# A change to a kernel

A Trainium2 kernel in Tile for eight cores. Each change is traced through the code before it is run; then its result is given, and at the end why.

## The inputs

From the reference program:

~~~python
kernel_name = 'mk_adj_ffn_d1_adj_r2_843f15'
~~~

The reference program's inputs, by name, type and shape, before any split over the cores:

~~~text
x: bfloat16 [128, 128, 384]
adj: bfloat16 [128, 128, 128]
L0_gnn_Wq: bfloat16 [384, 384]
L0_gnn_Wk: bfloat16 [384, 384]
L0_gnn_Wv: bfloat16 [384, 384]
L0_gnn_bv: bfloat16 [384]
L0_gnn_Wo: bfloat16 [384, 384]
L0_gnn_bo: bfloat16 [384]
L0_ffn_Wqk: bfloat16 [384, 768]
L0_ffn_bqk: bfloat16 [768]
L0_ffn_Wv: bfloat16 [3, 384, 128]
L0_ffn_bv: bfloat16 [3, 128]
L0_ffn_conv_w: bfloat16 [128, 1, 3]
L0_ffn_conv_b: bfloat16 [128]
L0_ffn_glob: bfloat16 [4, 128]
L0_ffn_pos_bias: bfloat16 [64, 64]
L0_ffn_Wg1: bfloat16 [384, 32]
L0_ffn_bg1: bfloat16 [32]
L0_ffn_Wg2: bfloat16 [32, 3]
L0_ffn_bg2: bfloat16 [3]
L0_ffn_Wp: bfloat16 [384, 384]
L0_ffn_bp: bfloat16 [384]
~~~

## The kernel

This version passes the check below.

~~~python
import math
import concourse.tile as tile
from concourse import mybir, bass
from concourse.masks import make_identity
from concourse.libnrt import logical_to_physical_core_id, PhysicalAddress, get_dma_mask_from_physical
BF = mybir.dt.bfloat16
F32 = mybir.dt.float32
AF = mybir.ActivationFunctionType
ALU = mybir.AluOpType
AX = mybir.AxisListType
ET = mybir.EngineType
NB = 16
GB = 4
NG = NB // GB
C = 384
NCH = 3
H = 12
def input_shard_spec():
    return {"x": (("core_a", "core_b", "hbm"), None, None), "adj": (("core_a", "core_b", "hbm"), None, None)}
def kernel(tc, ins, outs):
    nc = tc.nc
    x, adj = ins["x"], ins["adj"]
    out = outs[0]
    pe, dve, act, pool = nc.tensor, nc.vector, nc.scalar, nc.gpsimd
    s_gnn = float(C) ** -0.5
    s_ffn = 1.0 / math.sqrt(128.0)
    with tc.sbuf_pool(name="const", bufs=1) as cp, tc.sbuf_pool(name="work", bufs=2) as wp, \
            tc.psum_pool(name="ps", bufs=1) as pp:
        def att_bank(dt=F32, name="att"):
            return pp.tile([128, 512], F32, name=name, tag="att", bufs=4)
        def gen_bank(dt=F32):
            if dt == F32:
                return pp.tile([128, 512], F32, name="gen", tag="gen", bufs=4)
            return pp.tile([128, 1024], BF, name="genb", tag="gen", bufs=4)
        xs = []
        for g in range(NG):
            t = cp.tile([128, GB, C], BF, name=f"x{g}")
            xs.append(t)
        ad = []
        for g in range(NG):
            ad.append(cp.tile([128, GB, 128], BF, name=f"adj{g}"))
        raw = {}
        mine = [cp.tile([128, GB, C], BF, name=f"mine{i}") for i in range(NG)]
        for b in range(GB):
            nc.sync.dma_start(out=xs[0][:, b, :], in_=x[b])
        for n, eng in (("Wq", nc.scalar), ("Wk", nc.sync), ("Wv", nc.scalar), ("Wo", nc.sync)):
            raw[n] = mine[len(raw)]
            eng.dma_start(out=raw[n][:, 0:NCH, :], in_=ins["L0_gnn_" + n][:, :].rearrange("(c p) f -> p c f", p=128))
        nc.sync.dma_start(out=ad[0][:], in_=adj[0:GB].rearrange("b p f -> p b f"))
        bvb = cp.tile([128, H, 33], BF, name="bvb")
        pool.memset(bvb[:], 1.0)
        bv2b = cp.tile([128, 3 * 129 + 33], BF, name="bv2b")
        pool.memset(bv2b[:], 1.0)
        wv2 = cp.tile([128, NCH, 3 * 129 + 33], BF, name="wv2")
        pool.memset(wv2[:], 0.0)
        def bcast(ap1d):
            return ap1d.partition_broadcast(128)
        nc.scalar.dma_start(out=bvb[:, :, 0:32], in_=bcast(ins["L0_gnn_bv"][:].rearrange("(h d) -> h d", d=32)))
        bob = cp.tile([128, C], BF, name="bob")
        nc.scalar.dma_start(out=bob[:], in_=bcast(ins["L0_gnn_bo"][:]))
        brow = cp.tile([128, C], BF, name="brow")
        pool.memset(brow[:], 0.0)
        nc.scalar.dma_start(out=brow[0:1, :], in_=ins["L0_ffn_bqk"][0:C].unsqueeze(0))
        cb = cp.tile([128, 1], BF, name="cb")
        nc.scalar.dma_start(out=cb[:], in_=ins["L0_ffn_conv_b"][:].unsqueeze(1))
        cw = cp.tile([128, 3], BF, name="cw")
        nc.scalar.dma_start(out=cw[:], in_=ins["L0_ffn_conv_w"][:, :, :].rearrange("p a b -> p (a b)"))
        wqk = cp.tile([128, NCH, 2 * C], BF, name="wqk")
        nc.sync.dma_start(out=wqk[:], in_=ins["L0_ffn_Wqk"][:, :].rearrange("(c p) f -> p c f", p=128))
        for e in range(3):
            nc.scalar.dma_start(out=wv2[:, :, 129 * e:129 * e + 128],
                                in_=ins["L0_ffn_Wv"][e].rearrange("(c p) f -> p c f", p=128))
            nc.scalar.dma_start(out=bv2b[:, 129 * e:129 * e + 128], in_=bcast(ins["L0_ffn_bv"][e]))
        nc.scalar.dma_start(out=wv2[:, :, 387:419], in_=ins["L0_ffn_Wg1"][:, :].rearrange("(c p) f -> p c f", p=128))
        nc.scalar.dma_start(out=bv2b[:, 387:419], in_=bcast(ins["L0_ffn_bg1"][:]))
        wpj = cp.tile([128, NCH, C], BF, name="wpj")
        nc.sync.dma_start(out=wpj[:], in_=ins["L0_ffn_Wp"][:, :].rearrange("(c p) f -> p c f", p=128))
        bpb = cp.tile([128, C], BF, name="bpb")
        nc.scalar.dma_start(out=bpb[:], in_=bcast(ins["L0_ffn_bp"][:]))
        wg2 = cp.tile([128, 32, 3], BF, name="wg2")
        nc.scalar.dma_start(out=wg2[:], in_=bcast(ins["L0_ffn_Wg2"][:, :]))
        bg2 = cp.tile([128, 3], BF, name="bg2")
        nc.scalar.dma_start(out=bg2[:], in_=bcast(ins["L0_ffn_bg2"][:]))
        for g in range(1, NG):
            nc.sync.dma_start(out=xs[g][:], in_=x[GB * g:GB * g + GB].rearrange("b p f -> p b f"))
            nc.sync.dma_start(out=ad[g][:], in_=adj[GB * g:GB * g + GB].rearrange("b p f -> p b f"))
        ident = cp.tile([128, 128], BF, name="ident")
        make_identity(nc, ident[:])
        idv = ident[:, 0:128].rearrange("p (g r) -> p r g", g=4)
        selc = cp.tile([128, 3], F32, name="selc")
        dve.tensor_reduce(out=selc[:], in_=idv[:, 0:3, :], axis=AX.X, op=ALU.max)
        sel = cp.tile([128, 3, 128], BF, name="sel")
        dve.tensor_copy(out=sel[:], in_=selc[:].unsqueeze(2).to_broadcast([128, 3, 128]))
        mk = cp.tile([128, 128], F32, name="mk")
        mkT = cp.tile([128, 128], BF, name="mkT")
        zero = cp.tile([128, 128], BF, name="zero")
        pool.memset(zero[:], 0.0)
        pool.affine_select(out=mk[:], in_=zero[:], pattern=[[-1, 128]], compare_op=ALU.is_ge, fill=-1e30,
                           base=0, channel_multiplier=1)
        pool.affine_select(out=mkT[:], in_=zero[:], pattern=[[1, 128]], compare_op=ALU.is_ge, fill=-1e30,
                           base=0, channel_multiplier=-1)
        nhalf = cp.tile([128, 1], F32, name="nhalf")
        pool.memset(nhalf[:], -0.5)
        wT = {}
        for n in ("Wq", "Wk", "Wv", "Wo"):
            if n == "Wv":
                wT[n] = cp.tile([128, NCH, H, 33], BF, name="T" + n)
                pool.memset(wT[n][:], 0.0)
            else:
                wT[n] = cp.tile([128, NCH, C], BF, name="T" + n)
            for c in range(NCH):
                ps = gen_bank(BF)
                for o in range(NCH):
                    pe.transpose(ps[:, o * 128:(o + 1) * 128], raw[n][:, o, c * 128:(c + 1) * 128], ident[:])
                if n == "Wv":
                    act.activation(out=wT[n][:, c, :, 0:32], in_=ps[:, 0:C].rearrange("p (h d) -> p h d", d=32), func=AF.Copy)
                else:
                    dve.tensor_copy(out=wT[n][:, c, :], in_=ps[:, 0:C])
        cws = cp.tile([128, 3], F32, name="cws")
        dve.tensor_copy(out=cws[:], in_=cw[:])
        cbs = cp.tile([128, 1], F32, name="cbs")
        dve.tensor_scalar(out=cbs[:], in0=cb[:], scalar1=s_ffn, scalar2=None, op0=ALU.mult)
        e0 = cp.tile([128, 128], BF, name="e0")
        pool.memset(e0[:], 0.0)
        pool.memset(e0[0:1, :], 1.0)
        wg2t = cp.tile([128, 3, 33], F32, name="wg2t")
        dve.tensor_copy(out=wg2t[:, :, 0:32], in_=wg2[:].rearrange("p d e -> p e d"))
        dve.tensor_copy(out=wg2t[:, :, 32], in_=bg2[:])
        tie = cp.tile([128, 3], F32, name="tie")
        for e in range(3):
            pool.memset(tie[:, e:e + 1], 1.0 - e * 2.0 ** -22)
        negm = [cp.tile([128, 4, 32], BF, name=f"negm{i}") for i in range(2)]
        for t in negm:
            pool.memset(t[:], 0.0)
        qp = [cp.tile([128, 3, 130], BF, name=f"qp{i}") for i in range(3)]
        for t in qp:
            pool.memset(t[:], 0.0)
        gat = [nc.dram_tensor(f"gat{i}", [7, GB, 128, C], BF) for i in range(NG)]
        state = {}
        def norm_coef(mv, tag):
            ve = wp.tile([128, 1], F32, name="ve" + tag, bufs=3)
            pool.tensor_scalar(out=ve[:], in0=mv[:, 1:2], scalar1=1e-5, scalar2=None, op0=ALU.add)
            rs = wp.tile([128, 1], F32, name="rs" + tag, bufs=3)
            pool.tensor_tensor(out=rs[:], in0=ve[:], in1=nhalf[:], op=ALU.pow)
            nb = wp.tile([128, 1], F32, name="nb" + tag, bufs=3)
            pool.tensor_scalar(out=nb[:], in0=mv[:, 0:1], scalar1=rs[:], scalar2=-1.0, op0=ALU.mult, op1=ALU.mult)
            return rs, nb
        def stats(src, tag):
            st = wp.tile([128, 6], F32, name="st" + tag, bufs=3)
            dve.bn_stats(out=st[:], in_=src)
            mv = wp.tile([128, 2], F32, name="mv" + tag, bufs=3)
            dve.bn_aggr(out=mv[:], in_=st[:])
            return mv
        def transpose3(src, tag):
            ps = gen_bank(BF)
            for c in range(NCH):
                pe.transpose(ps[:, c * 128:(c + 1) * 128], src[:, c * 128:(c + 1) * 128], ident[:])
            xT = wp.tile([128, NCH, 128], BF, name="xT" + tag, bufs=2)
            act.activation(out=xT[:].rearrange("p c t -> p (c t)"), in_=ps[:, 0:C], func=AF.Copy)
            return xT
        def st_a(t):
            g, b = divmod(t, GB)
            xt = xs[g][:, b, :]
            rs, nb = norm_coef(stats(xt, "a"), "a")
            xn = wp.tile([128, C], BF, name="xna", bufs=2)
            pool.tensor_scalar(out=xn[:], in0=xt, scalar1=rs[:], scalar2=nb[:], op0=ALU.mult, op1=ALU.add)
            xT = transpose3(xn[:], "a")
            xb = wp.tile([128, C], F32, name="xb", bufs=3)
            pool.tensor_tensor(out=xb[:], in0=xt, in1=bob[:], op=ALU.add)
            qk = []
            for n, sc in (("Wq", 0.5 * s_gnn), ("Wk", 1.0)):
                ps = gen_bank()
                for o in range(NCH):
                    for c in range(NCH):
                        pe.matmul(ps[:, o * 128:(o + 1) * 128], lhsT=wT[n][:, c, o * 128:(o + 1) * 128], rhs=xT[:, c, :],
                                  start=c == 0, stop=c == NCH - 1)
                dst = wp.tile([128, NCH, 128], BF, name="T" + n, bufs=3)
                act.activation(out=dst[:].rearrange("p c t -> p (c t)"), in_=ps[:, 0:C], func=AF.Copy, scale=sc)
                qk.append(dst)
            ps = gen_bank()
            for c in range(NCH):
                pe.matmul(ps[:, 0:396], lhsT=xT[:, c, :], rhs=wT["Wv"][:, c].rearrange("p h d -> p (h d)"),
                          start=c == 0, stop=c == NCH - 1)
            va = wp.tile([128, H, 33], BF, name="va", bufs=3)
            dve.tensor_tensor(out=va[:].rearrange("p h d -> p (h d)"), in0=ps[:, 0:396],
                              in1=bvb[:].rearrange("p h d -> p (h d)"), op=ALU.add)
            state["a", t] = (qk[0], qk[1], va, xb)
        def st_b(t):
            g, b = divmod(t, GB)
            qT, kT, va, xb = state["a", t]
            S = [att_bank() for _ in range(4)]
            for c in range(NCH):
                for r in range(4):
                    pe.matmul(S[r][:, c * 128:(c + 1) * 128], lhsT=qT[32 * r:32 * r + 32, c, :],
                              rhs=kT[32 * r:32 * r + 32, c, :], start=True, stop=True)
            ng = negm[t % 2]
            m = wp.tile([128, 4, 3], F32, name="m", bufs=3)
            junk = wp.tile([128, H, 128], BF, name="junk", bufs=2)
            for r in range(4):
                for c in range(NCH):
                    dve.tensor_tensor_reduce(out=junk[:, 3 * r + c, :], in0=S[r][:, c * 128:(c + 1) * 128],
                                             in1=ad[g][:, b, :], scale=1.0, scalar=-3e38,
                                             op0=ALU.add, op1=ALU.max, accum_out=m[:, r, c:c + 1])
            dve.tensor_scalar(out=ng[:, :, 0:3], in0=m[:], scalar1=-1.0, scalar2=None, op0=ALU.mult)
            mz = wp.tile([128, 4, 3], F32, name="mz", bufs=3)
            pool.tensor_scalar(out=mz[:], in0=m[:], scalar1=0.0, scalar2=None, op0=ALU.is_equal)
            pm = gen_bank(BF)
            pe.transpose(pm[:, 0:128], ng[:].rearrange("p r c -> p (r c)"), ident[:])
            mT = wp.tile([128, 128], BF, name="mT", bufs=2)
            act.activation(out=mT[:], in_=pm[:, 0:128], func=AF.Copy)
            state["b", t] = (mT, mz)
        def st_c(t):
            g, b = divmod(t, GB)
            qT, kT, va, xb = state.pop(("a", t))
            mT, mz = state.pop(("b", t))
            pT = wp.tile([128, 4, 3, 128], BF, name="pT", bufs=2)
            Ts = []
            for r in range(4):
                T = att_bank()
                Ts.append(T)
                pe.matmul(T[:, 0:C].rearrange("p (c t) -> p c t", c=NCH), lhsT=ad[g][:, b, :],
                          rhs=ident[:].unsqueeze(1).to_broadcast([128, 3, 128]), start=True, stop=False)
            for c in range(NCH):
                for r in range(4):
                    rows = slice(32 * r, 32 * r + 32)
                    pe.matmul(Ts[r][:, c * 128:(c + 1) * 128], lhsT=kT[rows, c, :], rhs=qT[rows, c, :],
                              start=False, stop=False)
            for c in range(NCH):
                for r in range(4):
                    rows = slice(32 * r, 32 * r + 32)
                    pe.matmul(Ts[r][:, c * 128:(c + 1) * 128], lhsT=sel[rows, c, :], rhs=mT[rows, :],
                              start=False, stop=c == 2)
            for r in range(4):
                act.activation(out=pT[:, r].rearrange("p c t -> p (c t)"), in_=Ts[r][:, 0:C], func=AF.Exp, scale=2.0)
            yb = gen_bank()
            yv = yb[:, 0:396].rearrange("p (h d) -> p h d", d=33)
            for h in range(H):
                pe.matmul(yb[:, 33 * h:33 * h + 33], lhsT=pT[:, h % 4, h // 4, :], rhs=va[:, h, :],
                          start=True, stop=True)
            keep = wp.tile([128, 3, 4], F32, name="keep", bufs=2)
            sums = yv[:, :, 32].rearrange("p (c r) -> p c r", r=4)
            dve.scalar_tensor_tensor(out=keep[:], in0=sums, scalar=128.0, in1=mz[:].rearrange("p r c -> p c r"),
                                     op0=ALU.not_equal, op1=ALU.is_ge)
            rc = wp.tile([128, 3, 4], F32, name="rc", bufs=2)
            dve.reciprocal(out=rc[:], in_=sums)
            dve.tensor_tensor(out=rc[:], in0=rc[:], in1=keep[:], op=ALU.mult)
            y = wp.tile([128, H, 32], BF, name="y", bufs=2)
            dve.tensor_tensor(out=y[:], in0=yv[:, :, 0:32],
                              in1=rc[:].rearrange("p c r -> p (c r)").unsqueeze(2).to_broadcast([128, H, 32]), op=ALU.mult)
            yT = transpose3(y[:].rearrange("p h d -> p (h d)"), "y")
            po = gen_bank()
            for c in range(NCH):
                pe.matmul(po[:, 0:C], lhsT=yT[:, c, :], rhs=wT["Wo"][:, c, :], start=c == 0, stop=c == NCH - 1)
            x1 = wp.tile([128, C], BF, name="x1", bufs=4)
            dve.tensor_tensor(out=x1[:], in0=po[:, 0:C], in1=xb[:], op=ALU.add)
            state["x1", t] = x1
        def st_d(t):
            x1 = state["x1", t]
            rs, nb = norm_coef(stats(x1[:], "b"), "b")
            xb = wp.tile([128, C], F32, name="xb2", bufs=3)
            pool.tensor_tensor(out=xb[:], in0=x1[:], in1=bpb[:], op=ALU.add)
            xn = wp.tile([128, C], BF, name="xnb", bufs=2)
            dve.tensor_scalar(out=xn[:], in0=x1[:], scalar1=rs[:], scalar2=nb[:], op0=ALU.mult, op1=ALU.add)
            xT = transpose3(xn[:], "b")
            q2 = qp[t % 3]
            ps = gen_bank()
            for o in range(NCH):
                oc = slice(o * 128, (o + 1) * 128)
                for c in range(NCH):
                    pe.matmul(ps[:, oc], lhsT=wqk[:, c, oc], rhs=xT[:, c, :], start=c == 0, stop=False)
                pe.matmul(ps[:, oc], lhsT=brow[:, oc], rhs=e0[:], start=False, stop=True)
            act.activation(out=q2[:, :, 1:129], in_=ps[:, 0:C].rearrange("p (c t) -> p c t", c=NCH),
                           func=AF.Copy, scale=s_ffn)
            ps = gen_bank()
            for o in range(NCH):
                for c in range(NCH):
                    pe.matmul(ps[:, o * 128:(o + 1) * 128], lhsT=wqk[:, c, C + o * 128:C + (o + 1) * 128], rhs=xT[:, c, :],
                              start=c == 0, stop=c == NCH - 1)
            k2 = wp.tile([128, NCH, 128], BF, name="k2", bufs=3)
            act.activation(out=k2[:].rearrange("p c t -> p (c t)"), in_=ps[:, 0:C], func=AF.Copy)
            ca = wp.tile([128, 128], F32, name="ca", bufs=2)
            dve.tensor_scalar(out=ca[:], in0=q2[:, 0, 0:128], scalar1=cws[:, 0:1], scalar2=cbs[:, 0:1],
                              op0=ALU.mult, op1=ALU.add)
            dve.scalar_tensor_tensor(out=ca[:], in0=q2[:, 0, 1:129], scalar=cws[:, 1:2], in1=ca[:], op0=ALU.mult, op1=ALU.add)
            qc = wp.tile([128, 128], BF, name="qc", bufs=3)
            dve.scalar_tensor_tensor(out=qc[:], in0=q2[:, 0, 2:130], scalar=cws[:, 2:3], in1=ca[:], op0=ALU.mult, op1=ALU.add)
            ps = gen_bank()
            for c in range(NCH):
                pe.matmul(ps[:, 0:420], lhsT=xT[:, c, :], rhs=wv2[:, c, :], start=c == 0, stop=c == NCH - 1)
            v2 = wp.tile([128, 387], BF, name="v2", bufs=3)
            dve.tensor_tensor(out=v2[:], in0=ps[:, 0:387], in1=bv2b[:, 0:387], op=ALU.add)
            g1 = wp.tile([128, 33], F32, name="g1", bufs=2)
            dve.tensor_tensor(out=g1[:], in0=ps[:, 387:420], in1=bv2b[:, 387:420], op=ALU.add)
            gm = wp.tile([128, 3, 33], F32, name="gm", bufs=2)
            dve.scalar_tensor_tensor(out=gm[:], in0=g1[:].unsqueeze(1).to_broadcast([128, 3, 33]), scalar=0.0,
                                     in1=wg2t[:], op0=ALU.max, op1=ALU.mult)
            L = wp.tile([128, 3], F32, name="L", bufs=2)
            dve.tensor_reduce(out=L[:], in_=gm[:], axis=AX.X, op=ALU.add)
            v = {k: wp.tile([128, 1], F32, name="g_" + k, bufs=2) for k in ("nmx", "s", "r", "nr", "mn", "sw", "rw")}
            dve.tensor_reduce(out=v["nmx"][:], in_=L[:], axis=AX.X, op=ALU.max, negate=True)
            E = wp.tile([128, 3], F32, name="E", bufs=2)
            act.activation(out=E[:], in_=L[:], func=AF.Exp, bias=v["nmx"][:], accum_out=v["s"][:])
            dve.reciprocal(out=v["r"][:], in_=v["s"][:])
            pool.tensor_scalar(out=v["nr"][:], in0=v["r"][:], scalar1=-1.0, scalar2=None, op0=ALU.mult)
            W = wp.tile([128, 3], F32, name="W", bufs=2)
            act.activation(out=W[:], in_=E[:], func=AF.Exp, scale=v["r"][:], bias=v["nr"][:])
            key = wp.tile([128, 3], F32, name="key", bufs=2)
            dve.scalar_tensor_tensor(out=key[:], in0=E[:], scalar=1e-37, in1=tie[:], op0=ALU.max, op1=ALU.mult)
            dve.tensor_reduce(out=v["mn"][:], in_=key[:], axis=AX.X, op=ALU.min)
            W2 = wp.tile([128, 3], F32, name="W2", bufs=3)
            dve.scalar_tensor_tensor(out=W2[:], in0=key[:], scalar=v["mn"][:], in1=W[:], op0=ALU.is_gt, op1=ALU.mult)
            dve.tensor_reduce(out=v["sw"][:], in_=W2[:], axis=AX.X, op=ALU.add)
            dve.reciprocal(out=v["rw"][:], in_=v["sw"][:])
            W3 = wp.tile([128, 3], F32, name="W3", bufs=3)
            dve.tensor_scalar(out=W3[:], in0=W2[:], scalar1=v["rw"][:], scalar2=None, op0=ALU.mult)
            state["d", t] = (q2, qc, k2, v2, W3, xb)
        def st_e(t):
            g, b = divmod(t, GB)
            q2, qc, k2, v2, W3, xb = state.pop(("d", t))
            qe = [qc[:], q2[:, 1, 1:129], q2[:, 2, 1:129]]
            S = gen_bank()
            for e in range(3):
                pe.matmul(S[:, e * 128:(e + 1) * 128], lhsT=qe[e], rhs=k2[:, e, :], start=True, stop=True)
            m = wp.tile([128, 3], F32, name="m2", bufs=2)
            junk = wp.tile([128, 3, 128], BF, name="junk2", bufs=2)
            for e in range(3):
                dve.tensor_tensor_reduce(out=junk[:, e, :], in0=S[:, e * 128:(e + 1) * 128], in1=mk[:], scale=1.0,
                                         scalar=-3e38, op0=ALU.add, op1=ALU.max, accum_out=m[:, e:e + 1])
            ng = wp.tile([128, 3], BF, name="ng2", bufs=2)
            dve.tensor_scalar(out=ng[:], in0=m[:], scalar1=-1.0, scalar2=None, op0=ALU.mult)
            T = gen_bank()
            pe.matmul(T[:, 0:C].rearrange("p (c t) -> p c t", c=3), lhsT=ident[:],
                      rhs=mkT[:].unsqueeze(1).to_broadcast([128, 3, 128]), start=True, stop=False)
            for e in range(3):
                pe.matmul(T[:, e * 128:(e + 1) * 128], lhsT=k2[:, e, :], rhs=qe[e], start=False, stop=False)
            for e in range(3):
                pe.matmul(T[:, e * 128:(e + 1) * 128], lhsT=ng[:, e:e + 1].to_broadcast([128, 128]), rhs=ident[:],
                          start=False, stop=e == 2)
            pT = wp.tile([128, C], BF, name="pT2", bufs=2)
            act.activation(out=pT[:], in_=T[:, 0:C], func=AF.Exp)
            yb = gen_bank()
            for e in range(3):
                pe.matmul(yb[:, 129 * e:129 * e + 129], lhsT=pT[:, e * 128:(e + 1) * 128],
                          rhs=v2[:, 129 * e:129 * e + 129], start=True, stop=True)
            yv = yb[:, 0:387].rearrange("p (e d) -> p e d", d=129)
            rc = wp.tile([128, 3], F32, name="rc2", bufs=2)
            dve.reciprocal(out=rc[:], in_=yv[:, :, 128])
            dve.tensor_tensor(out=rc[:], in0=rc[:], in1=W3[:], op=ALU.mult)
            y = wp.tile([128, 3, 128], BF, name="y2", bufs=2)
            dve.tensor_tensor(out=y[:], in0=yv[:, :, 0:128], in1=rc[:].unsqueeze(2).to_broadcast([128, 3, 128]), op=ALU.mult)
            yT = transpose3(y[:].rearrange("p e d -> p (e d)"), "y2")
            po = gen_bank()
            for e in range(3):
                pe.matmul(po[:, 0:C], lhsT=yT[:, e, :], rhs=wpj[:, e, :], start=e == 0, stop=e == 2)
            dve.tensor_tensor(out=mine[g][:, b, :], in0=po[:, 0:C], in1=xb[:], op=ALU.add)
        def send(cc, i):
            ov = out.rearrange("(r c b) p f -> c r b p f", r=8, c=NG)[i]
            for arm in tc.SwitchCoreId([ET.Pool, ET.SP], n=128):
                rank = arm.logical % 8
                if rank == 0:
                    if i == 0:
                        cc.wait_entry_barrier(synchronizes=[])
                    cc.wait_inc(cc.sems[i], 3 * 16 + 4 * 8, acquire=[gat[i][:, :, :, :]])
                    for r in range(8):
                        if r == 0:
                            nc.sync.dma_start(out=ov[r].rearrange("b p f -> p b f"), in_=mine[i][:])
                        else:
                            nc.sync.dma_start(out=ov[r], in_=gat[i][r - 1])
                else:
                    dphys = logical_to_physical_core_id(arm.logical - rank, arm.node_id_4)
                    dst = PhysicalAddress.from_phys(dphys, node_id=arm.node_id_4)
                    mask = get_dma_mask_from_physical(int(arm) % 128, dphys)
                    cc.remote_dma(gat[i][rank - 1].rearrange("b p f -> p b f"), mine[i][:], remote_sem=cc.sems[i],
                                  pid=dst.pnc, routing_id=dst.rid, dma_engine_mask=mask)
        with tc.collective(replica_groups=[list(range(8))], shared_outs=[t[:, :, :, :] for t in gat], sems=NG) as cc:
            stages = [(st_e, 4), (st_d, 3), (st_c, 2), (st_b, 1), (st_a, 0)]
            for t in range(NB + 4):
                for f, lag in stages:
                    if 0 <= t - lag < NB:
                        f(t - lag)
                if t - 4 >= 0 and (t - 4) % GB == GB - 1:
                    send(cc, (t - 4) // GB)
~~~

## The check

Each version is built for the chip and then run in the instruction-level simulator with its race detector on. The run must end, and the outputs must be finite and agree with the reference within bounds. A version can fail by a data race, a semaphore race, a deadlock, NaN or inf, wrong values, a read of memory that it has not written, or a refusal by the build. The simulator fills memory that was never written with NaN and refuses most reads of bytes that still belong to an earlier tile. Tile gives a tile its slot at its first write; tiles of one tag take their slots in the order in which the code first writes them, while other ready work may be reordered; a deadlock over slots is found when the kernel is built.

## Change 1, to the kernel above

~~~diff
--- before.py
+++ after.py
@@ -56,8 +56,9 @@
         def bcast(ap1d):
             return ap1d.partition_broadcast(128)
         nc.scalar.dma_start(out=bvb[:, :, 0:32], in_=bcast(ins["L0_gnn_bv"][:].rearrange("(h d) -> h d", d=32)))
-        bob = cp.tile([128, C], BF, name="bob")
-        nc.scalar.dma_start(out=bob[:], in_=bcast(ins["L0_gnn_bo"][:]))
+        borow = cp.tile([128, C], BF, name="borow")
+        pool.memset(borow[:], 0.0)
+        nc.scalar.dma_start(out=borow[0:1, :], in_=ins["L0_gnn_bo"][:].unsqueeze(0))
         brow = cp.tile([128, C], BF, name="brow")
         pool.memset(brow[:], 0.0)
         nc.scalar.dma_start(out=brow[0:1, :], in_=ins["L0_ffn_bqk"][0:C].unsqueeze(0))
@@ -158,25 +159,28 @@
             xT = wp.tile([128, NCH, 128], BF, name="xT" + tag, bufs=2)
             act.activation(out=xT[:].rearrange("p c t -> p (c t)"), in_=ps[:, 0:C], func=AF.Copy)
             return xT
-        def st_a(t):
+        def a0(t):
             g, b = divmod(t, GB)
             xt = xs[g][:, b, :]
             rs, nb = norm_coef(stats(xt, "a"), "a")
-            xn = wp.tile([128, C], BF, name="xna", bufs=2)
+            xn = wp.tile([128, C], BF, name="xna", bufs=3)
             pool.tensor_scalar(out=xn[:], in0=xt, scalar1=rs[:], scalar2=nb[:], op0=ALU.mult, op1=ALU.add)
-            xT = transpose3(xn[:], "a")
-            xb = wp.tile([128, C], F32, name="xb", bufs=3)
-            pool.tensor_tensor(out=xb[:], in0=xt, in1=bob[:], op=ALU.add)
-            qk = []
-            for n, sc in (("Wq", 0.5 * s_gnn), ("Wk", 1.0)):
-                ps = gen_bank()
-                for o in range(NCH):
-                    for c in range(NCH):
-                        pe.matmul(ps[:, o * 128:(o + 1) * 128], lhsT=wT[n][:, c, o * 128:(o + 1) * 128], rhs=xT[:, c, :],
-                                  start=c == 0, stop=c == NCH - 1)
-                dst = wp.tile([128, NCH, 128], BF, name="T" + n, bufs=3)
-                act.activation(out=dst[:].rearrange("p c t -> p (c t)"), in_=ps[:, 0:C], func=AF.Copy, scale=sc)
-                qk.append(dst)
+            state["xna", t] = xn
+        def a1(t):
+            state["xTa", t] = transpose3(state.pop(("xna", t))[:], "a")
+        def a2(t, n):
+            xT = state["xTa", t]
+            ps = gen_bank()
+            for o in range(NCH):
+                for c in range(NCH):
+                    pe.matmul(ps[:, o * 128:(o + 1) * 128], lhsT=wT[n][:, c, o * 128:(o + 1) * 128], rhs=xT[:, c, :],
+                              start=c == 0, stop=c == NCH - 1)
+            dst = wp.tile([128, NCH, 128], BF, name="T" + n, bufs=3)
+            act.activation(out=dst[:].rearrange("p c t -> p (c t)"), in_=ps[:, 0:C], func=AF.Copy,
+                           scale=0.5 * s_gnn if n == "Wq" else 1.0)
+            state[n, t] = dst
+        def a3(t):
+            xT = state.pop(("xTa", t))
             ps = gen_bank()
             for c in range(NCH):
                 pe.matmul(ps[:, 0:396], lhsT=xT[:, c, :], rhs=wT["Wv"][:, c].rearrange("p h d -> p (h d)"),
@@ -184,10 +188,10 @@
             va = wp.tile([128, H, 33], BF, name="va", bufs=3)
             dve.tensor_tensor(out=va[:].rearrange("p h d -> p (h d)"), in0=ps[:, 0:396],
                               in1=bvb[:].rearrange("p h d -> p (h d)"), op=ALU.add)
-            state["a", t] = (qk[0], qk[1], va, xb)
-        def st_b(t):
+            state["va", t] = va
+        def b1(t):
             g, b = divmod(t, GB)
-            qT, kT, va, xb = state["a", t]
+            qT, kT = state["Wq", t], state["Wk", t]
             S = [att_bank() for _ in range(4)]
             for c in range(NCH):
                 for r in range(4):
@@ -204,16 +208,16 @@
             dve.tensor_scalar(out=ng[:, :, 0:3], in0=m[:], scalar1=-1.0, scalar2=None, op0=ALU.mult)
             mz = wp.tile([128, 4, 3], F32, name="mz", bufs=3)
             pool.tensor_scalar(out=mz[:], in0=m[:], scalar1=0.0, scalar2=None, op0=ALU.is_equal)
+            state["mz", t] = mz
+        def b2(t):
             pm = gen_bank(BF)
-            pe.transpose(pm[:, 0:128], ng[:].rearrange("p r c -> p (r c)"), ident[:])
+            pe.transpose(pm[:, 0:128], negm[t % 2][:].rearrange("p r c -> p (r c)"), ident[:])
             mT = wp.tile([128, 128], BF, name="mT", bufs=2)
             act.activation(out=mT[:], in_=pm[:, 0:128], func=AF.Copy)
-            state["b", t] = (mT, mz)
-        def st_c(t):
+            state["mT", t] = mT
+        def c1(t):
             g, b = divmod(t, GB)
-            qT, kT, va, xb = state.pop(("a", t))
-            mT, mz = state.pop(("b", t))
-            pT = wp.tile([128, 4, 3, 128], BF, name="pT", bufs=2)
+            qT, kT = state.pop(("Wq", t)), state.pop(("Wk", t))
             Ts = []
             for r in range(4):
                 T = att_bank()
@@ -225,18 +229,26 @@
                     rows = slice(32 * r, 32 * r + 32)
                     pe.matmul(Ts[r][:, c * 128:(c + 1) * 128], lhsT=kT[rows, c, :], rhs=qT[rows, c, :],
                               start=False, stop=False)
+            state["T", t] = Ts
+        def c2(t):
+            Ts, mT = state.pop(("T", t)), state.pop(("mT", t))
             for c in range(NCH):
                 for r in range(4):
                     rows = slice(32 * r, 32 * r + 32)
                     pe.matmul(Ts[r][:, c * 128:(c + 1) * 128], lhsT=sel[rows, c, :], rhs=mT[rows, :],
                               start=False, stop=c == 2)
+            pT = wp.tile([128, 4, 3, 128], BF, name="pT", bufs=2)
             for r in range(4):
                 act.activation(out=pT[:, r].rearrange("p c t -> p (c t)"), in_=Ts[r][:, 0:C], func=AF.Exp, scale=2.0)
+            state["pT", t] = pT
+        def c3(t):
+            pT, va, mz = state.pop(("pT", t)), state.pop(("va", t)), state.pop(("mz", t))
             yb = gen_bank()
             yv = yb[:, 0:396].rearrange("p (h d) -> p h d", d=33)
-            for h in range(H):
-                pe.matmul(yb[:, 33 * h:33 * h + 33], lhsT=pT[:, h % 4, h // 4, :], rhs=va[:, h, :],
-                          start=True, stop=True)
+            for r in range(4):
+                for c in range(NCH):
+                    h = 4 * c + r
+                    pe.matmul(yb[:, 33 * h:33 * h + 33], lhsT=pT[:, r, c, :], rhs=va[:, h, :], start=True, stop=True)
             keep = wp.tile([128, 3, 4], F32, name="keep", bufs=2)
             sums = yv[:, :, 32].rearrange("p (c r) -> p c r", r=4)
             dve.scalar_tensor_tensor(out=keep[:], in0=sums, scalar=128.0, in1=mz[:].rearrange("p r c -> p c r"),
@@ -247,21 +259,30 @@
             y = wp.tile([128, H, 32], BF, name="y", bufs=2)
             dve.tensor_tensor(out=y[:], in0=yv[:, :, 0:32],
                               in1=rc[:].rearrange("p c r -> p (c r)").unsqueeze(2).to_broadcast([128, H, 32]), op=ALU.mult)
-            yT = transpose3(y[:].rearrange("p h d -> p (h d)"), "y")
+            state["y", t] = y
+        def c4(t):
+            state["yT", t] = transpose3(state.pop(("y", t))[:].rearrange("p h d -> p (h d)"), "y")
+        def c5(t):
+            g, b = divmod(t, GB)
+            yT = state.pop(("yT", t))
             po = gen_bank()
-            for c in range(NCH):
-                pe.matmul(po[:, 0:C], lhsT=yT[:, c, :], rhs=wT["Wo"][:, c, :], start=c == 0, stop=c == NCH - 1)
+            pe.matmul(po[:, 0:C], lhsT=ident[:], rhs=xs[g][:, b, :], start=True, stop=False)
+            pe.matmul(po[:, 0:C], lhsT=e0[:], rhs=borow[:], start=False, stop=False)
+            for c in range(NCH):
+                pe.matmul(po[:, 0:C], lhsT=yT[:, c, :], rhs=wT["Wo"][:, c, :], start=False, stop=c == NCH - 1)
             x1 = wp.tile([128, C], BF, name="x1", bufs=4)
-            dve.tensor_tensor(out=x1[:], in0=po[:, 0:C], in1=xb[:], op=ALU.add)
-            state["x1", t] = x1
-        def st_d(t):
-            x1 = state["x1", t]
+            act.activation(out=x1[:], in_=po[:, 0:C], func=AF.Copy)
             rs, nb = norm_coef(stats(x1[:], "b"), "b")
+            xn = wp.tile([128, C], BF, name="xnb", bufs=2)
+            dve.tensor_scalar(out=xn[:], in0=x1[:], scalar1=rs[:], scalar2=nb[:], op0=ALU.mult, op1=ALU.add)
             xb = wp.tile([128, C], F32, name="xb2", bufs=3)
             pool.tensor_tensor(out=xb[:], in0=x1[:], in1=bpb[:], op=ALU.add)
-            xn = wp.tile([128, C], BF, name="xnb", bufs=2)
-            dve.tensor_scalar(out=xn[:], in0=x1[:], scalar1=rs[:], scalar2=nb[:], op0=ALU.mult, op1=ALU.add)
-            xT = transpose3(xn[:], "b")
+            state["xnb", t] = xn
+            state["xb2", t] = xb
+        def d1(t):
+            state["xTb", t] = transpose3(state.pop(("xnb", t))[:], "b")
+        def d2(t):
+            xT = state["xTb", t]
             q2 = qp[t % 3]
             ps = gen_bank()
             for o in range(NCH):
@@ -271,6 +292,15 @@
                 pe.matmul(ps[:, oc], lhsT=brow[:, oc], rhs=e0[:], start=False, stop=True)
             act.activation(out=q2[:, :, 1:129], in_=ps[:, 0:C].rearrange("p (c t) -> p c t", c=NCH),
                            func=AF.Copy, scale=s_ffn)
+            ca = wp.tile([128, 128], F32, name="ca", bufs=2)
+            pool.tensor_scalar(out=ca[:], in0=q2[:, 0, 0:128], scalar1=cws[:, 0:1], scalar2=cbs[:, 0:1],
+                               op0=ALU.mult, op1=ALU.add)
+            pool.scalar_tensor_tensor(out=ca[:], in0=q2[:, 0, 1:129], scalar=cws[:, 1:2], in1=ca[:], op0=ALU.mult, op1=ALU.add)
+            qc = wp.tile([128, 128], BF, name="qc", bufs=3)
+            pool.scalar_tensor_tensor(out=qc[:], in0=q2[:, 0, 2:130], scalar=cws[:, 2:3], in1=ca[:], op0=ALU.mult, op1=ALU.add)
+            state["qe", t] = [qc[:], q2[:, 1, 1:129], q2[:, 2, 1:129]]
+        def d3(t):
+            xT = state["xTb", t]
             ps = gen_bank()
             for o in range(NCH):
                 for c in range(NCH):
@@ -278,12 +308,9 @@
                               start=c == 0, stop=c == NCH - 1)
             k2 = wp.tile([128, NCH, 128], BF, name="k2", bufs=3)
             act.activation(out=k2[:].rearrange("p c t -> p (c t)"), in_=ps[:, 0:C], func=AF.Copy)
-            ca = wp.tile([128, 128], F32, name="ca", bufs=2)
-            dve.tensor_scalar(out=ca[:], in0=q2[:, 0, 0:128], scalar1=cws[:, 0:1], scalar2=cbs[:, 0:1],
-                              op0=ALU.mult, op1=ALU.add)
-            dve.scalar_tensor_tensor(out=ca[:], in0=q2[:, 0, 1:129], scalar=cws[:, 1:2], in1=ca[:], op0=ALU.mult, op1=ALU.add)
-            qc = wp.tile([128, 128], BF, name="qc", bufs=3)
-            dve.scalar_tensor_tensor(out=qc[:], in0=q2[:, 0, 2:130], scalar=cws[:, 2:3], in1=ca[:], op0=ALU.mult, op1=ALU.add)
+            state["k2", t] = k2
+        def d4(t):
+            xT = state.pop(("xTb", t))
             ps = gen_bank()
             for c in range(NCH):
                 pe.matmul(ps[:, 0:420], lhsT=xT[:, c, :], rhs=wv2[:, c, :], start=c == 0, stop=c == NCH - 1)
@@ -313,11 +340,9 @@
             dve.reciprocal(out=v["rw"][:], in_=v["sw"][:])
             W3 = wp.tile([128, 3], F32, name="W3", bufs=3)
             dve.tensor_scalar(out=W3[:], in0=W2[:], scalar1=v["rw"][:], scalar2=None, op0=ALU.mult)
-            state["d", t] = (q2, qc, k2, v2, W3, xb)
-        def st_e(t):
-            g, b = divmod(t, GB)
-            q2, qc, k2, v2, W3, xb = state.pop(("d", t))
-            qe = [qc[:], q2[:, 1, 1:129], q2[:, 2, 1:129]]
+            state["v2", t], state["W3", t] = v2, W3
+        def f1(t):
+            qe, k2 = state["qe", t], state["k2", t]
             S = gen_bank()
             for e in range(3):
                 pe.matmul(S[:, e * 128:(e + 1) * 128], lhsT=qe[e], rhs=k2[:, e, :], start=True, stop=True)
@@ -328,6 +353,9 @@
                                          scalar=-3e38, op0=ALU.add, op1=ALU.max, accum_out=m[:, e:e + 1])
             ng = wp.tile([128, 3], BF, name="ng2", bufs=2)
             dve.tensor_scalar(out=ng[:], in0=m[:], scalar1=-1.0, scalar2=None, op0=ALU.mult)
+            state["ng2", t] = ng
+        def f2(t):
+            qe, k2, ng = state.pop(("qe", t)), state.pop(("k2", t)), state.pop(("ng2", t))
             T = gen_bank()
             pe.matmul(T[:, 0:C].rearrange("p (c t) -> p c t", c=3), lhsT=ident[:],
                       rhs=mkT[:].unsqueeze(1).to_broadcast([128, 3, 128]), start=True, stop=False)
@@ -338,6 +366,9 @@
                           start=False, stop=e == 2)
             pT = wp.tile([128, C], BF, name="pT2", bufs=2)
             act.activation(out=pT[:], in_=T[:, 0:C], func=AF.Exp)
+            state["pT2", t] = pT
+        def f3(t):
+            pT, v2, W3 = state.pop(("pT2", t)), state.pop(("v2", t)), state.pop(("W3", t))
             yb = gen_bank()
             for e in range(3):
                 pe.matmul(yb[:, 129 * e:129 * e + 129], lhsT=pT[:, e * 128:(e + 1) * 128],
@@ -348,7 +379,12 @@
             dve.tensor_tensor(out=rc[:], in0=rc[:], in1=W3[:], op=ALU.mult)
             y = wp.tile([128, 3, 128], BF, name="y2", bufs=2)
             dve.tensor_tensor(out=y[:], in0=yv[:, :, 0:128], in1=rc[:].unsqueeze(2).to_broadcast([128, 3, 128]), op=ALU.mult)
-            yT = transpose3(y[:].rearrange("p e d -> p (e d)"), "y2")
+            state["y2", t] = y
+        def f4(t):
+            state["y2T", t] = transpose3(state.pop(("y2", t))[:].rearrange("p e d -> p (e d)"), "y2")
+        def f5(t):
+            g, b = divmod(t, GB)
+            yT, xb = state.pop(("y2T", t)), state.pop(("xb2", t))
             po = gen_bank()
             for e in range(3):
                 pe.matmul(po[:, 0:C], lhsT=yT[:, e, :], rhs=wpj[:, e, :], start=e == 0, stop=e == 2)
@@ -372,11 +408,15 @@
                     mask = get_dma_mask_from_physical(int(arm) % 128, dphys)
                     cc.remote_dma(gat[i][rank - 1].rearrange("b p f -> p b f"), mine[i][:], remote_sem=cc.sems[i],
                                   pid=dst.pnc, routing_id=dst.rid, dma_engine_mask=mask)
+        order = [(a1, 0), (b2, 1), (c1, 1), (f2, 3), (c2, 1), (lambda t: a2(t, "Wq"), 0), (f3, 3), (lambda t: a2(t, "Wk"), 0),
+                 (d1, 2), (c3, 1), (a3, 0), (f4, 3), (b1, 0), (d2, 2), (f5, 3), (c4, 1), (d3, 2), (d4, 2), (c5, 1),
+                 (f1, 2), (a0, -1)]
         with tc.collective(replica_groups=[list(range(8))], shared_outs=[t[:, :, :, :] for t in gat], sems=NG) as cc:
-            stages = [(st_e, 4), (st_d, 3), (st_c, 2), (st_b, 1), (st_a, 0)]
-            for t in range(NB + 4):
-                for f, lag in stages:
-                    if 0 <= t - lag < NB:
-                        f(t - lag)
-                if t - 4 >= 0 and (t - 4) % GB == GB - 1:
-                    send(cc, (t - 4) // GB)
+            with tc.manual_schedule(engines={ET.PE}):
+                a0(0)
+                for s in range(NB + 3):
+                    for f, lag in order:
+                        if 0 <= s - lag < NB:
+                            f(s - lag)
+                    if s - 3 >= 0 and (s - 3) % GB == GB - 1:
+                        send(cc, (s - 3) // GB)
~~~

### Trace

1. The hunks, in order.
- `bob` (broadcast tile) becomes `borow`, the same [128, 384] BF: memset to 0 on Pool, then a DMA into row 0.
- `st_a` becomes `a0`, `a1`, `a2`, `a3`. Tag `xna` goes from 2 to 3 bufs, and the F32 tag `xb` disappears.
- `st_b` becomes `b1`, `b2`, touching `negm[t % 2]`, `mz`, `mT`.
- `st_c` becomes `c1` to `c5`: the `yb` loop is reordered, x and bo are added on PE, `x1` is written by ACT, and the second norm moves into `c5`.
- `st_d` becomes `d1` to `d4`, with the convolution moved to Pool.
- `st_e` becomes `f1` to `f5`.
- The driver gets an `order` list with lags from -1 to 3, `tc.manual_schedule(engines={ET.PE})`, and `send` at lag 3.

2. `borow`. Are rows 1 to 127 defined? `pool.memset(borow[:], 0.0)` covers all rows, and the DMA writes `borow[0:1, :]` with 384 values. Tile orders this overlap of writes. The readers are the `e0` matmuls in `c5`, and `e0` is memset to 0 with row 0 set to 1. All 128 rows are finite. `bob` has no remaining reader: its only use was the removed `pool.tensor_tensor(... in1=bob[:])`.

3. Names by hand. For step s the list runs a1(s), b2(s-1), c1(s-1), f2(s-3), c2(s-1), Wq(s), f3(s-3), Wk(s), d1(s-2), c3(s-1), a3(s), f4(s-3), b1(s), d2(s-2), f5(s-3), c4(s-1), d3, d4(s-2), c5(s-1), f1(s-2), a0(s+1).
- s=0: `a0(0)` ran before the loop, so `a1(0)` pops `("xna", 0)`. Wq, Wk and a3 read `xTa`; b1(0) finds Wq and Wk; a0(1) follows.
- s=1: b2(0) reads negm[0], c1(0) pops Wq/Wk, c2(0) pops T and mT, c3(0) pops pT, va and mz, c4 pops y, c5 pops yT and leaves `xnb`, `xb2`.
- s=2: d1(0) pops xnb; d2, d3, d4 use `xTb`, and only d4 pops it; f1(0) reads qe, k2.
- s=3: f2(0) pops qe, k2, ng2; f3(0) pops pT2, v2, W3; f4, f5(0) follow, with `xb2` from s=1.
- s=9 repeats this with t = 9, 8, 7, 6 and 10 for a0.
- s=18: only f2 to f5 of t=15 run, then send(3).
Every pop follows its store, and each key is popped once.

4. Are the rotated slots deep enough?
- `xb2`, 3 bufs: c5(t) at t+1, last read f5(t) at t+3. At step s, f5(s-3) precedes c5(s-1), so two are live.
- `TWq`/`TWk`, `va`, `mz`, 3 bufs: written at t, last read at t+1, so at most two are live.
- `k2`, `qc`, `v2`, `W3`, 3 bufs: written at t+2, last read at t+3, so two are live.
- `mT`, `pT`, `y`, `y2`, `pT2`, 2 bufs: produced and consumed within one step.
- `ng2`, 2 bufs: f1(t) to f2(t) in the next step.
- `xTa`, `xTb`, `xTy`, `xTy2`, 2 bufs: within one step.
- `xna`, `xnb`: one step.
No tile outlives its tag's rotation.

5. Fixed buffers. `negm`: b1(s) writes negm[s%2] while b2(s-1) earlier read the other one; b1(s+1) reuses the one b2(s-1) read, and Tile tracks that. `qp[t % 3]`: d2(t) writes at t+2, f2(t) last reads at t+3, and the next writer d2(t+3) is at t+5. Columns 0 and 129 keep the zeros of the memset, since ACT writes `q2[:, :, 1:129]`.

6. Can PE, now held to code order, block on PSUM? Tag `att` has 4 banks and `gen` 4, eight in all. At s=1, c1(0) writes four T tiles in the slots of b1(0)'s S; the release of S is b1's DVE reduces, which need only `ad` and S. c2(0) finishes T and ACT's Exp frees it. b1(1) then takes those four. Between c1 and c2 PE does only f2(s-3), in a gen bank. Does c2 wait on something PE has not reached? It reads `mT`, from b2 earlier in the list. No cycle there.

7. `gen`: each tile is filled and evacuated by the stage that takes it. The evacuators need SBUF data from earlier code: c3 needs `mz` from b1(s-1), f3 needs `W3` from d4, f5 needs `xb2` from c5. None needs a later PE instruction. DVE, ACT and Pool remain free for the scheduler, which honours those dependences. The order closes without a cycle.

8. Accumulation groups. The T group spans c1 and c2: `start=True` over columns 0 to 383 of each bank, then `start=False`. The Trainium skill's PSUM page says a first matmul clears bits for its whole bank and quadrants, so could an intervening start break it? The only one is in f2, whose bank is tag `gen`; two live tiles do not share a bank. Row tile r writes only `Ts[r]` in c1 and c2 and only `S[r]` in b1, so different row tiles use different banks.

9. The `c5` bank. `ident` with `xs` starts columns 0:384 and adds x exactly; `e0` with `borow` adds bo to every token row; three `yT` products follow, with stop at c=2. That is the former sum po + x + bo, in fp32. ACT writes `x1` as BF from PSUM, the same single rounding as before. `xs` is never rewritten.

10. The `yb` loop: h = 4*c + r with `pT[:, r, c, :]` matches the former h%4 and h//4. All 12 regions are single matmuls on disjoint 33 columns, the last ending at 396, so order does not matter.

11. Convolution on Pool. Operands: `q2` BF, `ca` F32, `cws`, `cbs` F32 [128,1] scalars, all in SBUF; the GPSIMD page forbids only PSUM, and `q2` was already evacuated by ACT. That page warns that consecutive Pool instructions are no barrier across cores; here every instruction reads the partitions it writes, so each core sees its own data, and Tile adds dependences besides. The in-place `ca` uses the same index for input and output. Is `pool.scalar_tensor_tensor` accepted by the builder? The Trainium skill does not say; the printed code shows Pool `tensor_scalar` and `tensor_tensor`, pow included, but not this one. This stays open as a refusal risk.

12. `send`. At s=6, f5(3) has written mine[0][:, 3] before `send(cc, 0)`; s=10, 14, 18 give i=1, 2, 3. The counts 3*16 + 4*8 and the remote increments are untouched. Pool may sit in the arm on mine[i], whose inputs all come from earlier code. `raw` aliases of `mine` were read by the setup transposes, before the first f5. The bodies of `manual_schedule` and the switch are not printed; PE has no instruction in the arms.

13. Weighing. Slots, names, banks and arithmetic close. The riskiest new access is the T group left open across f2, closed by `att_bank()` against `gen_bank()`; the code-ordered PE closes by step 7. What remains is acceptance of the Pool `scalar_tensor_tensor` and of a manual PE schedule around the switch. The forecast is a pass, with a build refusal as the main alternative.

Verdict before the run: it passes the check (chance of passing: 77 in 100).

### Result

The version was refused by the build.

~~~text
ValueError: I-695: Engine Pool is invalid for TensorScalarPtr instruction. Must be DVE. A scalar_tensor_tensor runs only on the Vector engine (DVE), and the compiler refuses the program. Use nc.vector.scalar_tensor_tensor
~~~

## Trying a fix

Step 11 left this refusal open: both `pool.scalar_tensor_tensor` calls in `d2`, writing `ca` and `qc`, produce the TensorScalarPtr instruction that I-695 allows only on DVE. Both must move to `dve`; the accepted form `pool.tensor_scalar` can keep the first tap on Pool.

~~~diff
--- before.py
+++ after.py
@@ -296,7 +296,7 @@
             pool.tensor_scalar(out=ca[:], in0=q2[:, 0, 0:128], scalar1=cws[:, 0:1], scalar2=cbs[:, 0:1],
                                op0=ALU.mult, op1=ALU.add)
-            pool.scalar_tensor_tensor(out=ca[:], in0=q2[:, 0, 1:129], scalar=cws[:, 1:2], in1=ca[:], op0=ALU.mult, op1=ALU.add)
+            dve.scalar_tensor_tensor(out=ca[:], in0=q2[:, 0, 1:129], scalar=cws[:, 1:2], in1=ca[:], op0=ALU.mult, op1=ALU.add)
             qc = wp.tile([128, 128], BF, name="qc", bufs=3)
-            pool.scalar_tensor_tensor(out=qc[:], in0=q2[:, 0, 2:130], scalar=cws[:, 2:3], in1=ca[:], op0=ALU.mult, op1=ALU.add)
+            dve.scalar_tensor_tensor(out=qc[:], in0=q2[:, 0, 2:130], scalar=cws[:, 2:3], in1=ca[:], op0=ALU.mult, op1=ALU.add)
             state["qe", t] = [qc[:], q2[:, 1, 1:129], q2[:, 2, 1:129]]
         def d3(t):
~~~

The two DVE calls are those of the passing kernel, so the refusal goes. `ca` now passes from Pool to DVE, an overlap that Tile orders, and no tile or slot is added. `pool.tensor_scalar` with two pointer scalars already stands in the norm of the passing kernel. The remaining risk is a fault that the refusal hid, in the manual PE order around `send` or in its slots; it weighs less than the closed fault. Chance of passing: 85 in 100.

The patched version passed the check.

The run confirms that the refusal is gone and that the order around `send` passes; the patched version was not run on a chip. The patch cures the fault for the check and gives up two of the three taps on Pool. "Both must move to `dve`" is too strong: a Pool `tensor_scalar` followed by a Pool `tensor_tensor`, forms already in the passing kernel, would express each of these two taps, though no run tested that.

## Why change 1 failed

The deciding rule comes from the build message: `scalar_tensor_tensor` runs only on the Vector engine, whatever its operands, shapes or order. Either Pool call in `d2` was enough for the refusal. Before the change both calls were `dve.scalar_tensor_tensor`, which kept them within the rule.

On a chip. The build refuses this version, so no program exists and nothing reaches a chip.

The trace in hindsight. Step 11 reached the very call and left it open as a refusal risk. It first argued legality from memory access alone, "the GPSIMD page forbids only PSUM", though access to SBUF says nothing about which instructions an engine accepts. Step 13 then forecast a pass.

The printed code gave a hint short of proof: every `scalar_tensor_tensor` in the passing kernel is on `dve`, while Pool is given `tensor_scalar`, `tensor_tensor`, `memset` and `affine_select`. The change was therefore the first use of this instruction on Pool, and that deserved more weight.

Step 11's account of Q7 cores never bore on the result. Step 13's other doubt, a manual PE schedule around the switch, did not come true: the patched version keeps `tc.manual_schedule(engines={ET.PE})` and passes. Step 9's "former sum" differs in the order of its fp32 additions, which the check's bounds accept here.

Step 4 counts two live tiles for `k2`, `qc`, `v2` and `W3`. In code order there is one, because `f2(s-3)` and `f3(s-3)` stand in `order` before the stages that write the next tiles. The overcount is on the safe side of 3 bufs.

To carry over. When a change moves an instruction to another engine, check that the engine accepts that instruction itself, apart from whether it can reach the operands: `scalar_tensor_tensor` is refused on Pool and must stay on the Vector engine.
